# A change to a kernel

A Trainium2 kernel in raw Bass. Each change is traced through the code before it is run; then its result is given, and at the end why.

## The inputs

From the reference program:

~~~python
kernel_name = 'mk_gnn_ffn_d1_gnn_r8_21ac81'
~~~

The reference program's inputs, by name, type and shape:

~~~text
x: float32 [6250, 256]
src: int32 [206250]
dst: int32 [206250]
L0_gnn_W1: float32 [256, 256]
L0_gnn_b1: float32 [256]
L0_gnn_W2: float32 [256, 256]
L0_gnn_b2: float32 [256]
L0_ffn_Wr: float32 [256, 8]
L0_ffn_br: float32 [8]
L0_ffn_ln_g: float32 [8, 256]
L0_ffn_ln_b: float32 [8, 256]
L0_ffn_W1: float32 [8, 256, 1024]
L0_ffn_b1: float32 [8, 1024]
L0_ffn_W2: float32 [8, 1024, 256]
L0_ffn_b2: float32 [8, 256]
~~~

## The kernel

This version passes the check below. Parts that the changes do not touch are left out, as marked.

~~~python
import math
from contextlib import ExitStack
import concourse.bass as bass
from concourse import mybir
P = 128
D = 256
KF = D // P
NODES = 6250
BLOCKS = -(-NODES // P)
PAD_NODES = BLOCKS * P
ROWS = PAD_NODES + P
EDGES = 206250
EDGE_TILES = -(-EDGES // P)
WIN = 8
WINS = PAD_NODES // WIN
# ... lines 16 to 32 left out
fp16 = mybir.dt.float16
bf16 = mybir.dt.bfloat16
i32 = mybir.dt.int32
u16 = mybir.dt.uint16
ALU = mybir.AluOpType
ACT = mybir.ActivationFunctionType
AX = mybir.AxisListType
GRP = 13
GROUPS = EDGE_TILES // GRP
DIFFS = 6
HRING = 4
HTURNS = GROUPS // HRING
BANK = 512
RING = 4
U = 7
TURNS = BLOCKS // U
R = BLOCKS
LANES = 7
G = 3
ADJ_TURNS = BLOCKS
ADJ_ITEMS = ADJ_TURNS * R
BANKS = 4
COUNT_SCALE = 0.25
STEP = 2
BANK_ITEMS = 5
SPAN = BANK_ITEMS * STEP
BANKS_ALL = NODES // SPAN
COLS = -(-BANKS_ALL // P)
COL_ITEMS = BANK_ITEMS * P
ALL_ITEMS = COLS * COL_ITEMS
CELLS2 = STEP * BLOCKS
CHUNK = 4 * P
FOLDS = ((0, 2), (2, 4), (4, 5))
LANE_BANKS = 3
RING_BANKS = 4 * LANE_BANKS
SLOTS_R = RING_BANKS * BANK_ITEMS
SEEK_V = 3
FINE_V = 2
X_LOADS = 7
PAD_DST = 1 << 14
DENSE = 40
TAKEN = BLOCKS - DENSE
TAKE_MOST = 35
# ... lines 76 to 81 stand in the diff
TAKE_FROM, TAKE_END = 40, 505
TAKE_AT = [TAKE_FROM + i * (TAKE_END - TAKE_FROM) // len(TAKES) for i in range(len(TAKES))]
BANKS_D = DENSE * P // SPAN
COLS_D = BANKS_D // P
LAST = [(P * (b + 1) - 1) // SPAN for b in range(DENSE)]
FIRST_AT, FIRST_PARTS = 14, 6
assert FIRST_AT > LAST[0] + 1 and FIRST_AT + FIRST_PARTS < LAST[1] + BANKS
LAG_SUM, SUM_PARTS = 2, 10
LAG_COMBINE, LAG_HIGH, LAG_LOW = 12, 15, 28
X_EACH, X_RING = BLOCKS // X_LOADS, 2
XW_FIRST, XW_EACH = 17, 4
XW_LAST = XW_FIRST + (COLS - 1) * XW_EACH
LATE = BLOCKS - XW_LAST
LOW_LATER = 2
COL_BLOCKS = P * SPAN // P
PARTS = 5
ROW = D + EXPERTS
W_COLS = KF * HIDDEN
HELD = 4
W_EVERY = 3
TOP_ENDS = (8, 16, 24, 32, 40, 44, 49)
TOP_MOST = max(e - a for a, e in zip((0,) + TOP_ENDS, TOP_ENDS))
TOP_VALUE = 2048
VALUES = -(-PAD_NODES // TOP_VALUE)
LIST_RING = 4
ACT_VALUES, ACT_VALUES_LAST = 6, 4
M = 4
PAIR_TURNS = PAIRS // M
UNIT_COLS = PAIRS + -(-SINGLES // M) * M + 2
assert SINGLES >= EXPERTS and 2 * M < SINGLES + 1 and SINGLES <= 2 * M + 1
POOL_HOLDS = 3 * M + 3
assert NODES % SPAN == 0 and BLOCKS % X_LOADS == 0 and P % STEP == 0 and COLS + 2 <= X_LOADS
assert KF * HIDDEN == HB * D and TOP_ENDS[-1] == BLOCKS and VALUES * TOKEN_TILES <= BANK
assert W_EVERY * (2 * EXPERTS - 1) + 1 < BLOCKS
assert GROUPS * GRP == EDGE_TILES and HTURNS * HRING == GROUPS and TURNS * U == BLOCKS
assert R % LANES == 0 and G < BANKS and ITEMS <= ADJ_ITEMS and ADJ_ITEMS <= ITEM_COLS * P and PAIR_TURNS * M == PAIRS
PLAN_PARTS, PLAN = [], 0
for _places in (range(0, 17), range(17, 33), range(33, R)):
    _last = [min(_g + G, len(_places)) - 1 for _g in range(0, len(_places), G)]
    PLAN_PARTS.append((PLAN, _places, [_places[_j] for _j in _last]))
    PLAN += len(_places) + len(_last)
class Kernel:
    def __init__(self, nc, ctx, dram):
        self.nc, self.ctx, self.io = nc, ctx, dram
        self.top = (nc.sbuf_usable_end - BLOCKS * 2 * D * 2) // 64 * 64
    def sb(self, name, shape, dt):
        return self.ctx.enter_context(self.nc.sbuf_tensor(name, shape, dt))
    def dr(self, name, shape, dt):
        return self.nc.dram_tensor(name, shape, dt, kind="Internal").ap()
def local(nc, st, tag=""):
    def banks(name, shape, dt):
        n = -(-shape[1] // BANK) * BANK
        return st.enter_context(nc.psum_tensor(name + tag, [P, n], dt))[0:shape[0], 0:shape[1]]
# ... lines 135 to 142 left out
    return lambda name, shape, dt: st.enter_context(nc.sbuf_tensor(name + tag, shape, dt)), banks, sem
# ... lines 144 to 153 left out
def build_constants(k):
# ... lines 155 to 187 left out
    k.adj_in = [k.nc.alloc_semaphore(f"adj_in{q}") for q in range(ADJ_RING)]
    k.oh_at = (k.top - SLOTS_R * (P + CELLS2) * 2) // 64 * 64
    k.ring_at = (k.top - ADJ_RING * ADJ_HALF * P * 2) // 64 * 64
    k.adj_ring = nc.alloc_sbuf_tensor_at("adj_ring", [P, ADJ_RING, ADJ_HALF * P], fp16, offset=k.ring_at)
# ... lines 192 to 197 left out
ROW_ORDER = [r for n in range(BLOCKS) for r in rows_at(n)]
# ... lines 199 to 202 left out
ENDED = sorted(range(BLOCKS), key=lambda b: (DONE[b], b < DENSE))
PLACE = {b: i for i, b in enumerate(ENDED)}
def load_adj(k, eng, m):
    b, a = m // 2, m % 2 * ADJ_HALF
    n = min(ADJ_HALF, BLOCKS - a)
    eng.dma_start(k.adj_ring[:, m % ADJ_RING, 0:n * P], k.adj[b][:, a * P:(a + n) * P]).then_inc(k.adj_in[m % ADJ_RING], 16)
class Order:
    def __init__(self, taken):
        self.dense = DENSE if taken else BLOCKS
        self.slots = PARTS * self.dense
        done = {b: PARTS * b + PARTS - 1 for b in range(self.dense)}
        self.takes = {}
        begin = PARTS
        for g in range(BLOCKS - self.dense):
            end = PARTS * (1 + (g + 1) * (self.dense - 3) // TAKEN) + 1
            items = [i for i, (t, j) in enumerate(TAKES) if t == g]
            for i in items:
                self.takes[i] = begin + (i - items[0]) * (end + 1 - begin) // len(items)
            begin, done[self.dense + g] = end + 1, self.takes[items[-1]]
# ... lines 222 to 255 left out
def build_layer_one(k, gst):
# ... lines 257 to 259 left out
    k.rows = [own("rows0", [P, BLOCKS, 2 * D], fp16), nc.alloc_sbuf_tensor_at("rows1", [P, BLOCKS, 2 * D], fp16, offset=k.top)]
    xs = k.rows[1][:].bitcast(fp32)
    with ExitStack() as st:
        sb, pb, sem = local(nc, st)
        pool_of = k.rows[0][:].bitcast(i32).rearrange("p b d -> p (b d)")
# ... lines 265 to 321 left out
        code = spare[:, ALL_ITEMS:3 * ALL_ITEMS].bitcast(fp32).rearrange("p (c j e) -> p c j e", c=COLS, j=BANK_ITEMS)
        spare = spare[:, 3 * ALL_ITEMS:]
        to_lane = spare[:, 0:SPAN * P].rearrange("p (r n) -> p r n", r=SPAN)
        spare = spare[:, SPAN * P:]
        in_block = spare[:, 0:SPAN * COL_BLOCKS].rearrange("p (r b) -> p r b", r=SPAN)
        spare = spare[:, SPAN * COL_BLOCKS:]
        spread = spare[:, 0:SPAN * COLS * COL_BLOCKS].rearrange("p (r c b) -> p r c b", r=SPAN, c=COLS)
        below = oh_cell[:].rearrange("p r c -> p (r c)")[:, SLOTS_R * CELLS2 - ALL_ITEMS:]
        x_odd_at = k.oh_at + -(-2 * (2 * EDGE_TILES + 2 * COL_ITEMS) // 64) * 64
        x_odd = nc.alloc_sbuf_tensor_at("m_x_odd", [P, X_EACH, D], fp32, offset=x_odd_at)
        assert x_odd_at + X_EACH * D * 4 <= k.oh_at + 2 * (SLOTS_R * (P + CELLS2) - ALL_ITEMS)
        spare = oh_lane[:].rearrange("p r v -> p (r v)")
        junk_v, junk_a = (spare[:, n * EDGE_TILES:(n + 1) * EDGE_TILES].bitcast(bf16) for n in range(2))
        edges_h = spare[:, 2 * EDGE_TILES:2 * EDGE_TILES + 2 * COL_ITEMS].bitcast(i32).rearrange("p (j e) -> p j e", j=BANK_ITEMS)
        w = sb("m_w", [P, KF, D], fp32)
        brow = sb("m_b1", [P, D], fp32)
        x_even = sb("m_x_even", [P, TAKE_RING, D], fp32)
        x_bufs = (x_even, x_odd)
        act_in = sb("m_act_in", [P, 3, D], fp32)
        take_oh = sb("m_take_oh", [P, TAKE_HOTS * TAKE_GROUP, P], fp16)
        took = x_even[:].bitcast(fp16)
        assert nc.sbuf_base <= k.oh_at, nc.sbuf_base - k.oh_at
        ps = st.enter_context(nc.psum_tensor("mp", [P, BANKS * BANK], fp32))
        ps_o = [pb(f"mp_o{q}", [P, 2 * D], fp32) for q in range(2)]
        ps_x = [pb(f"mp_x{q}", [P, 2 * D], fp32) for q in range(2)]
        io_done, ones_done, signed_ready, below_ready, le_ready = (sem("m_" + x) for x in ("io", "ones", "signed", "below", "le_n"))
        (ids, step, heads_in, w_in, b_in, signs, tiles_ready, fine, first_ready, lanes_ready, codes_ready, t_done,
         t_copied, deg_ready, turn_ready, deg_t_done, rooted, dinv_ready, long_ready, long_done, fits_ready,
         var_ready, std_done, norm_ready, hi_done, lo_done) = (sem("m_" + x) for x in (
             "ids", "step", "heads_in", "w_in", "b_in", "signs", "tiles", "fine", "first", "lanes", "codes", "t_done",
             "t_copied", "deg", "turn", "deg_t", "rooted", "dinv", "long", "long_done", "fits", "var", "std",
             "norm", "hi", "lo"))
        (cells_ready, lane_ready, cell_ready, bank_done, emptied, looped, summed, half, agg_ready, act_ready,
         hi2_done, lo2_done, w_summed, w_ready, xw_done, xw_ready) = (sem("m_" + x) for x in (
             "cells", "lane_oh", "cell_oh", "bank", "emptied", "looped", "summed", "half", "agg", "act", "hi2", "lo2",
             "w_summed", "w_ready", "xw", "xw_ready"))
        valued, starts_sum, starts_ready, taken_in, take_ready, take_hot, take_used, rows0_out = (sem("m_" + x) for x in (
            "valued", "starts_sum", "starts", "taken_in", "take", "take_hot", "take_used", "rows0_out"))
        took_in = [sem(f"m_took{r}") for r in range(TAKE_RING)]
        xt_in = [sem(f"m_xt_in{g}") for g in range(X_LOADS)]
        x_in = [sem(f"m_x_in{g}") for g in range(X_LOADS)]
        chunk_in = [sem(f"m_chunk{c}") for c in range(COLS)]
        got = [sem(f"m_got{c}") for c in range(COLS)]
        stored = [sem(f"m_stored{q}") for q in range(2)]
        block = st.enter_context(nc.Block())
        ps_n = ps[:, 0:COLS * SPAN]
        ps_l = ps[0:1, BANK:BANK + 1]
        ps_starts = ps[:, 3 * BANK:3 * BANK + TAKEN]
        def bank(n):
            return ps[:, (n % BANKS) * BANK:(n % BANKS + 1) * BANK]
        def slot(n):
            return n % RING_BANKS * BANK_ITEMS
        def ps_late(b):
            return (ps_x[0], ps_x[1], ps_o[1])[(b - XW_LAST) % 3][:, 0:D]
        def dst_blocks(n):
            return sorted({n * SPAN // P, (n * SPAN + SPAN - 1) // P})
        def turned(b):
            g, o = b // X_EACH, b % X_EACH * P
            return xs[:, g * X_EACH:(g + 1) * X_EACH, :].rearrange("p b d -> p (b d)").rearrange(
                "p (c n) -> p c n", c=KF)[:, :, o:o + P]
        def halves(ap):
            return ap.rearrange("p (c n) -> p c n", c=KF)
        def xw_between(c):
            return range(XW_FIRST + (c - 1) * XW_EACH, XW_FIRST + c * XW_EACH)
        def at_lag(n, lag):
            return [b for b in ENDED if DONE[b] + lag == n]
        def copies(c):
            return 2 * len(FOLDS) * (c + 1) if c < COLS_D else 2 * len(FOLDS) * COLS_D + len(FOLDS)
        def ps_sum(b):
            return ps_o[b % 2] if b < DENSE else ps_x[(b - DENSE) % 2]
        STEPS = max(DONE) + LAG_LOW + 1
        @block.sync
        def _(sp):
            with nc.allow_non_contiguous_dma(reason="the first edge of each tile"):
                sp.dma_start(heads, k.io["heads"][None, :].to_broadcast([P, EDGE_TILES])).then_inc(heads_in, 16)
            sp.dma_start(w[:], k.io["L0_gnn_W1"].rearrange("(c p) n -> p c n", p=P)).then_inc(w_in, 16)
            def load_turned(g):
                o, n = g * X_EACH * P, X_EACH * P
                sp.dma_start(xs[:, g * X_EACH:(g + 1) * X_EACH, :].rearrange("p b d -> p (b d)").rearrange("p (c n) -> p c n", c=KF),
                             k.io["x_turned"][:, o:o + n].rearrange("(c p) n -> p c n", p=P)).then_inc(xt_in[g], 16)
            def load_x(g):
                n = X_EACH
                if g >= X_RING:
                    sp.wait_ge(norm_ready, (g - X_RING + 1) * X_EACH)
                sp.dma_start(x_bufs[g % X_RING][:, 0:n, :],
                             k.io["x"][g * n * P:(g + 1) * n * P, :].rearrange("(b p) d -> p b d", p=P)).then_inc(x_in[g], 16)
            load_turned(0)
            load_x(0)
            load_turned(1)
            load_x(1)
# ... lines 412 to 431 left out
            def together():
                def store_rows(g):
                    n = BLOCKS // X_LOADS
                    sp.wait_ge(lo_done, last_row(g) + 1)
                    sp.dma_start(k.rows_d[0][g * n * P:(g + 1) * n * P, :].rearrange("(b p) d -> p b d", p=P),
                                 k.rows[0][:, g * n:(g + 1) * n, :]).then_inc(rows0_out, 16)
# ... lines 438 to 452 left out
                for n in range(STEPS):
# ... lines 454 to 456 left out
                    if n == BANKS_D:
                        sp.wait_ge(bank_done, BANKS_D)
# ... lines 459 to 462 left out
                    for b in at_lag(n, LAG_LOW):
                        sp.wait_ge(lo2_done, PLACE[b] + 1)
                        sp.dma_start(k.rows_d[1][b * P:(b + 1) * P, :], k.rows[1][:, b, :]).then_inc(k.rows1_out, 16)
# ... lines 466 to 471 left out
        def _(pool):
# ... lines 473 to 501 left out
            def loop(b):
                pool.wait_ge(emptied, LAST[b] + 1)
# ... lines 504 to 510 left out
            def together():
                takes = iter(range(len(TAKES)))
                i = next(takes)
                for n in range(STEPS):
# ... lines 515 to 521 left out
                    while i is not None and n >= (TAKE_FROM - 12 if i < TAKE_RING else TAKE_AT[i - TAKE_RING]):
                        take(i)
                        i = next(takes, None)
# ... lines 525 to 527 left out
        def _(dve):
# ... lines 529 to 652 left out
            def lows(rows):
                for r in rows:
                    dve.wait_ge(hi_done, ROW_PLACE[r] + 1)
                    src = turned(r) if r < XW_LAST else halves(ps_late(r))
                    nc.vector.scalar_tensor_tensor(halves(k.rows[0][:, r, D:2 * D]), src, scale_in[:, r:r + 1],
                                                   halves(k.rows[0][:, r, 0:D]), ALU.mult, ALU.subtract).then_inc(lo_done, 1)
            def combine(b):
                i = PLACE[b]
                q = i % 3
                dve.wait_ge(summed, i + 1)
                if i >= 3:
                    dve.wait_ge(lo2_done, i - 2)
# ... lines 665 to 672 left out
            def low_half(b):
                i = PLACE[b]
                dve.wait_ge(hi2_done, i + 1)
                nc.vector.tensor_tensor(k.rows[1][:, b, D:2 * D], act_in[:, i % 3, :], k.rows[1][:, b, 0:D],
                                        ALU.subtract).then_inc(lo2_done, 1)
            def takes():
# ... lines 679 to 695 left out
            def together():
                dve.wait_ge(b_in, 16)
                for n in range(STEPS):
                    if n < BANKS_D:
                        if n % LANE_BANKS == 0:
                            m = min(LANE_BANKS, BANKS_D - n)
# ... lines 702 to 724 left out
                    if n == 4:
                        dve.wait_ge(taken_in, 16 * TAKEN)
                        takes()
# ... lines 728 to 738 left out
        def _(pe):
# ... lines 740 to 766 left out
            def weigh(*blocks):
                for b in blocks:
# ... lines 769 to 771 left out
                    for c in range(KF):
                        mm = nc.tensor.matmul(ps_o[b % 2][:, 0:D], turned(b)[:, c, :], w[:, c, :], start=c == 0, stop=c == KF - 1)
# ... lines 774 to 794 left out
            for r in range(SPAN):
                mm = nc.tensor.matmul(ps_o[0][:, 0:COLS * COL_BLOCKS], to_lane[:, r, :], spread[:, r].rearrange("p c b -> p (c b)"),
# ... lines 797 to 805 left out
            def sum_part(b, part, parts):
                q = b % 2
                order = [s for s in ROW_ORDER if s != b] + [b]
                if part == 0:
                    if b >= 2:
                        pe.wait_ge(agg_ready, PLACE[b - 2] + 1)
                    pe.wait_ge(emptied, LAST[b] + 1)
                if b == 0:
                    pe.wait_ge(lo_done, ROW_PLACE[order[(part + 1) * BLOCKS // parts - 1]] + 1 if part < parts - 1 else BLOCKS)
                for i in range(part * BLOCKS // parts, (part + 1) * BLOCKS // parts):
                    s = order[i]
                    if s == b:
                        pe.wait_ge(looped, b + 1)
                    mm = nc.tensor.matmul(ps_o[q], counts[:, q, s, :], k.rows[0][:, s, :], start=i == 0, stop=i == BLOCKS - 1)
                if part == parts - 1:
                    mm.then_inc(summed, 1)
            def take(i):
                g, j = TAKES[i]
                b, r, h = DENSE + g, i % TAKE_RING, i // TAKE_GROUP
                if j == 0 and g >= 2:
                    pe.wait_ge(agg_ready, PLACE[b - 2] + 1)
                if i % TAKE_GROUP == 0:
                    pe.wait_ge(take_hot, h + 1)
                pe.wait_ge(took_in[r], 16 * (i // TAKE_RING + 1))
                nc.tensor.matmul(ps_sum(b), take_oh[:, h % TAKE_HOTS * TAKE_GROUP + i % TAKE_GROUP, :], took[:, r, :], start=j == 0,
                                 stop=False).then_inc(take_used, 1)
                if i + 1 == len(TAKES) or TAKES[i + 1][0] > g:
                    nc.tensor.matmul(ps_sum(b), k.ident_h[:], k.rows[0][:, b, :], start=False, stop=True).then_inc(summed, 1)
            def together():
                pe.wait_ge(t_copied, copies(COLS - 1))
                for n in range(max(DONE) + 1):
                    if n < BANKS_D:
                        if n % LANE_BANKS == 0:
                            pe.wait_ge(lane_ready, n // LANE_BANKS + 1)
                            pe.wait_ge(cell_ready, n // LANE_BANKS + 1)
                        if n >= BANKS:
                            pe.wait_ge(emptied, n - BANKS + 1)
                        for i in range(BANK_ITEMS):
                            mm = nc.tensor.matmul(bank(n)[:, i * CELLS2:(i + 1) * CELLS2], oh_lane[:, slot(n) + i, :],
                                                  oh_cell[:, slot(n) + i, :], start=True, stop=True)
                        mm.then_inc(bank_done, 1)
                    if n < LATE:
                        weigh_late(XW_LAST + n)
                    if FIRST_AT <= n < FIRST_AT + FIRST_PARTS:
                        sum_part(0, n - FIRST_AT, FIRST_PARTS)
                    for i, at in enumerate(TAKE_AT):
                        if at == n:
                            take(i)
                    for b in range(1, DENSE):
# ... lines 855 to 860 stand in the diff
        def _(act):
            act.wait_ge(ones_done, 1)
            nc.scalar.activation(k.held_act[:], k.ones[:, 0:1], ACT.Sign)
            act.wait_ge(cells_ready, 1)
            act.wait_ge(heads_in, 16)
            for c in range(SEEK_V, COLS):
                if c > SEEK_V:
                    act.wait_ge(signs, c - SEEK_V)
                nc.scalar.activation(junk_a, heads, ACT.Sign, bias=aim_neg[:, c, 0:1],
                                     accum_out=cnt[:, c:c + 1]).then_inc(signs, 1)
            act.wait_ge(signs, COLS - SEEK_V)
            def refine(c):
                act.wait_ge(chunk_in[c], 16)
                for j in range(FINE_V, BANK_ITEMS):
                    o = (j - FINE_V) * CHUNK
                    if c:
                        act.wait_ge(fine, (BANK_ITEMS - FINE_V) * (c - 1) + j - FINE_V + 1)
                    nc.scalar.activation(junk_a[:, o:o + CHUNK], chunk[:, c, :], ACT.Sign, bias=aim_neg[:, c, j:j + 1],
                                         accum_out=over[:, c, j - FINE_V:j - FINE_V + 1]).then_inc(fine, 1)
            def keep(*blocks):
                for b in blocks:
                    act.wait_ge(xw_done, b + 1)
                    nc.scalar.activation(turned(b), halves(ps_o[b % 2][:, 0:D]), ACT.Copy).then_inc(xw_ready, 1)
            refine(0)
            refine(1)
            keep(0, 1)
            refine(2)
            keep(2, 3)
            refine(3)
            keep(4, 5)
            refine(4)
            keep(*range(6, XW_FIRST))
            for c in range(COLS):
                beside = list(xw_between(c + 1)) if c + 1 < COLS else []
                if c == 4:
                    act.wait_ge(io_done, 8)
                    act.wait_ge(first_ready, COLS)
                    for g in range(TAKEN):
                        a, o = divmod((DENSE + g) * P, P * SPAN)
                        part, j = o // SPAN, o % SPAN // STEP
                        nc.scalar.activation(start_val[:, g:g + 1], first[:, a, j:j + 1], ACT.Copy,
                                             scale=k.ident[:, part:part + 1]).then_inc(valued, 1)
# ... lines 903 to 921 left out
            nc.scalar.activation(root[:], ps_o[0][:, 0:BLOCKS], ACT.Sqrt, bias=k.ones[:, 0:1]).then_inc(rooted, 1)
            def empty(n):
                act.wait_ge(bank_done, n + 1)
                items = bank(n)[:, 0:BANK_ITEMS * CELLS2].rearrange("p (a h d) -> p h a d", a=BANK_ITEMS, d=STEP)
                first_dst = n * SPAN
                for b in dst_blocks(n):
                    q = b % 2
                    if b >= 2 and b * P >= first_dst:
                        act.wait_ge(stored[q], 16 * (b // 2))
                        act.wait_ge(summed, PLACE[b - 2] + 1)
# ... lines 932 to 935 left out
                last.then_inc(emptied, 1)
            def together():
                for n in range(STEPS):
                    if n < BANKS_D:
# ... lines 940 to 942 left out
                    for r in rows_at(n):
# ... lines 944 to 947 left out
                        nc.scalar.activation(halves(k.rows[0][:, r, 0:D]), turned(r) if r < XW_LAST else halves(ps_late(r)), ACT.Copy,
                                             scale=scale_in[:, r:r + 1]).then_inc(hi_done, 1)
                    for b in at_lag(n, LAG_HIGH):
                        act.wait_ge(act_ready, PLACE[b] + 1)
                        nc.scalar.activation(k.rows[1][:, b, 0:D], act_in[:, PLACE[b] % 3, :], ACT.Copy).then_inc(hi2_done, 1)
            act.wait_ge(fits_ready, 1)
            choose(k, nc.scalar, together)
def build_general_tables(k, gst):
# ... lines 956 to 963 left out
    with ExitStack() as st:
        sb, pb, sem = local(nc, st)
        spare = k.rows[0][:].bitcast(i32).rearrange("p b d -> p (b d)")
        dst = spare[:, 0:EDGE_TILES]
        part = spare[:, 1 * EDGE_TILES:1 * EDGE_TILES + EDGE_TILES]
# ... lines 969 to 1028 left out
        def _(dve):
            def apart():
# ... lines 1031 to 1036 left out
                link(nc.vector.tensor_single_scalar(part[:], dst[:], 7, ALU.arith_shift_right))
                link(nc.vector.tensor_copy(hi[:], part[:]))
                link(nc.vector.tensor_single_scalar(part[:], dst[:], P - 1, ALU.bitwise_and))
                nc.vector.tensor_scalar(minus_lo[:], part[:], -1.0, None, ALU.mult).then_inc(minus_ready, 1)
                link(nc.vector.tensor_copy(lo[:], part[:]))
# ... lines 1042 to 1143 left out
        def _(pool):
            def apart():
# ... lines 1146 to 1151 left out
                for c in range(ITEM_COLS):
                    if c >= 4:
                        pool.wait_ge(cell_ready, c - 3)
                    for rows, name in ((rows_s, "src"), (rows_d, "dst")):
                        pool.indirect_dma_start(
                            out=rows[:, c % 4, :], out_offset=None, in_=k.io[name].rearrange("(t e) -> t e", e=P),
# ... lines 1158 to 1160 left out
        def _(pe):
            def apart():
# ... lines 1163 to 1182 left out
                for c in range(ITEM_COLS):
                    for j, rows, ready in ((0, rows_l, lane_ready), (1, rows_c, cell_ready)):
# ... lines 1185 to 1187 left out
                        nc.tensor.transpose(ps_t[(2 * c + j) % 4][:], rows[:, c % 4, :], k.ident[:]).then_inc(t_done, 1)
            apart()
def build_general_rows(k):
    nc = k.nc
    xs = k.rows[1][:].bitcast(fp32)
    with ExitStack() as st:
# ... lines 1194 to 1205 left out
        def _(dve):
# ... lines 1207 to 1211 left out
            def apart():
# ... lines 1213 to 1218 left out
                for b in range(BLOCKS):
                    hi, lo = k.rows[0][:, b, 0:D], k.rows[0][:, b, D:2 * D]
# ... lines 1221 to 1231 left out
def build_general_adjacency(k):
    nc = k.nc
    with ExitStack() as st:
# ... lines 1235 to 1241 left out
        ps = st.enter_context(nc.psum_tensor("jp", [P, BANKS * BANK], fp32))
        (iota_done, cells_ready, lane_ready, cell_ready, item_done, emptied, zeroed, block_ready, zeros_set, looped, held) = (
            sem("j_" + x) for x in ("iota", "cells", "lane", "cell", "item", "emptied", "zeroed", "block", "zeros", "looped", "held"))
        stored = [sem(f"j_stored{q}") for q in range(2)]
        block = st.enter_context(nc.Block())
        def bank(j):
            return ps[:, (j % BANKS) * BANK:(j % BANKS) * BANK + CELLS]
# ... lines 1249 to 1286 left out
        def _(pe):
            regs = [nc.tensor.alloc_register(f"j_plan{m}") for m in range(max(len(b) + len(w) for _, b, w in PLAN_PARTS))]
            def items(i, q, uses, first):
                for base, places, waits in PLAN_PARTS:
                    n = len(places) + len(waits)
                    nc.tensor.load(regs[0:n], k.plan[0:1, bass.ds(i * PLAN + base, n)])
                    banks = [nc.tensor.snap(g, min_val=0, max_val=(BANKS - 1) * BANK) for g in regs[0:len(places)]]
                    begun = [nc.tensor.snap(g, min_val=1, max_val=WINS) for g in regs[len(places):n]]
                    for j, r in enumerate(places):
                        if r % LANES == 0:
                            pe.wait_ge(lane_ready, i * (R // LANES) + (r // LANES + 1))
                        if j % G == 0:
                            pe.wait_ge(zeroed, begun[j // G])
                        pe.wait_ge(cell_ready, i * R + r + 1)
                        nc.tensor.matmul(ps[:, bass.ds(banks[j], CELLS)], oh_lane[:, r, :], oh_cell[:, r, :],
# ... lines 1302 to 1306 left out
        def _(act):
            regs = [nc.scalar.alloc_register(f"j_end{m}") for m in range(BLOCK_WINS)]
            def empty(i, q, uses, first):
# ... lines 1310 to 1313 left out
                def zero(j):
                    act.wait_ge(emptied, i * BLOCK_WINS + (j + 1))
                    nc.scalar.activation(bank(j), zeros[:], ACT.Copy).then_inc(zeroed, 1)
                for j in range(BLOCK_WINS):
                    act.wait_ge(item_done, ends[j])
                    nc.scalar.activation(counts[:, q, :, j * WIN:(j + 1) * WIN],
                                         bank(j).rearrange("p (h d) -> p h d", d=WIN), ACT.Copy,
                                         scale=COUNT_SCALE).then_inc(emptied, 1)
# ... lines 1322 to 1325 left out
            def apart():
                act.wait_ge(zeros_set, 1)
                for j in range(BANKS):
                    nc.scalar.activation(bank(j), zeros[:], ACT.Copy).then_inc(zeroed, 1)
# ... lines 1330 to 1341 left out
def build_general_layer(k):
    nc = k.nc
    with ExitStack() as st:
# ... lines 1345 to 1353 left out
        ps_o = [pb(f"p_o{i}", [P, 2 * D], fp32) for i in range(2)]
# ... lines 1355 to 1358 left out
        adj_in = [sem(f"_adj_in{q}") for q in range(2)]
        block = st.enter_context(nc.Block())
        WEIGHTS = 32
        rows = k.rows[0]
        @block.sync
        def _(sp):
            def body():
                sp.dma_start(w[:], k.io["L0_gnn_W1"].rearrange("(c p) n -> p c n", p=P)).then_inc(w_in, 16)
                sp.dma_start(brow[:], k.io["L0_gnn_b1"][None, :].to_broadcast([P, D])).then_inc(w_in, 16)
                for b in range(BLOCKS):
# ... lines 1369 to 1371 left out
                    sp.dma_start(adj[:, q, :], k.adj[b]).then_inc(adj_in[q], 16)
            body()
        @block.tensor
        def _(pe):
            def sum_part(b, part):
                q = b % 2
                if part == 0:
                    pe.wait_ge(adj_in[q], 16 * (b // 2 + 1))
                    if b >= 2:
                        pe.wait_ge(agg_ready, b - 1)
                for s in range(part * BLOCKS // PARTS, (part + 1) * BLOCKS // PARTS):
                    mm = nc.tensor.matmul(ps_o[q], adj[:, q, s * P:(s + 1) * P], rows[:, s, :], start=s == 0,
                                          stop=s == BLOCKS - 1)
                if part == PARTS - 1:
# ... lines 1386 to 1400 left out
            def body():
                pe.wait_ge(w_in, WEIGHTS)
                for b in range(BLOCKS + 1):
                    for part in range(PARTS):
                        if b < BLOCKS:
                            sum_part(b, part)
                        if part == 1 and 1 <= b <= BLOCKS:
                            turn_over(b - 1)
                        if part == 2 and 1 <= b <= BLOCKS:
# ... lines 1410 to 1412 left out
        def _(act):
# ... lines 1414 to 1418 left out
            def body():
                for b in range(BLOCKS):
# ... lines 1421 to 1423 left out
                    nc.scalar.activation(k.rows[1][:, b, 0:D], pre[:, q, :], ACT.Copy).then_inc(hi_done, 1)
            body()
        @block.vector
        def _(dve):
            def combine(b):
# ... lines 1429 to 1433 left out
                nc.vector.tensor_scalar(agg[:, q, :], ps_o[q][:, 0:D], d, None, ALU.mult).then_inc(half, 1)
                dve.wait_ge(half, b + 1)
                nc.vector.scalar_tensor_tensor(agg[:, q, :], ps_o[q][:, D:2 * D], d, agg[:, q, :], ALU.mult,
                                               ALU.add).then_inc(agg_ready, 1)
            def body():
                dve.wait_ge(w_in, WEIGHTS)
                for b in range(BLOCKS):
# ... lines 1441 to 1448 left out
                    nc.vector.tensor_tensor(k.rows[1][:, b, D:2 * D], pre[:, q, :], k.rows[1][:, b, 0:D],
                                            ALU.subtract).then_inc(lo_done, 1)
            body()
def build_layer_two(k, order):
    nc = k.nc
    with ExitStack() as st:
# ... lines 1455 to 1464 left out
        adj = k.adj_ring
# ... lines 1466 to 1491 left out
        gate = sb("_gate", [P, 2, BLOCKS], fp32)
        dense = sb("_dense", [P, BLOCKS, EXPERTS], fp32)
        assert nc.sbuf_base <= k.ring_at, nc.sbuf_base - k.ring_at
        late_at = [-(-(k.w_back_at + HELD * 4 * W_COLS * 2 + EXPERTS * D * 4) // 64) * 64]
        def late(name, shape, dt):
            o = late_at[0]
            n = math.prod(shape[1:]) * (2 if dt in (fp16, bf16) else 4)
            late_at[0] = o + -(-n // 64) * 64
            assert late_at[0] <= k.top + BLOCKS * 2 * D * 2
            return nc.alloc_sbuf_tensor_at(name + k.tag, shape, dt, offset=o)
        ranks = late("o_inner", [P, BLOCKS, EXPERTS], fp32)
        tot = late("o_tot", [P, EXPERTS, BLOCKS], fp32)
        cum = late("o_cum", [P, EXPERTS, BLOCKS], fp32)
        going = late("o_going", [P, EXPERTS, BLOCKS], fp32)
        cnt = late("o_cnt", [P, EXPERTS], fp32)
        cnt_i = late("o_cnt_i", [P, EXPERTS], i32)
        tiles_i = late("o_tiles_i", [P, 2, EXPERTS], i32)
        tiles = late("o_tiles", [P, 2, EXPERTS], fp32)
        apart = late("o_apart", [P, 2, EXPERTS], fp32)
        ends = late("o_ends", [P, 2, EXPERTS], fp32)
        ends_at = late("o_ends_at", [P, EXPERTS], fp32)
        begin = late("o_begin", [P, 2, EXPERTS], fp32)
        begin_at = late("o_begin_at", [P, EXPERTS], fp32)
        single = late("o_single", [P, 1], fp32)
        shift = late("o_shift", [P, EXPERTS], fp32)
        past = late("o_past", [P, BLOCKS, EXPERTS], fp32)
        single_end = late("o_single_end", [1, EXPERTS], fp32)
        unit_at = late("o_unit_at", [1, UNITS], fp32)
        in_pair = late("o_in_pair", [1, UNITS], fp32)
        slot_f = late("o_slot_f", [P, 2, BLOCKS], fp32)
        place = late("o_slot", [P, 2, BLOCKS], i32)
        part_i = late("o_part_i", [P, 2, 2, BLOCKS], i32)
        tile_b = late("o_tile_b", [P, BLOCKS, 2, 2], bf16)
        value_h = late("o_value_h", [P, BLOCKS, 2, 2], fp16)
        lane_s = late("o_lane", [P, BLOCKS, 2, 2], bf16)
        le = late("o_le", [1, 2, UNITS, EXPERTS - 1], fp32)
        te = late("o_te", [1, 2, UNITS], fp32)
        tile_row = late("o_tile_row", [P, TOKEN_TILES], bf16)
        oh_lane = late("o_oh_lane", [P, LIST_RING, 2 * U, P], fp16)
        oh_tile = late("o_oh_tile", [P, LIST_RING, 2 * U, TOKEN_TILES], fp16)
        found = late("o_found", [P, VALUES, TOKEN_TILES], fp32)
        total = late("o_total", [P, TOKEN_TILES], fp32)
        unused = late("o_unused", [P, TOKEN_TILES], fp32)
        value_base = late("o_value_base", [P, VALUES, TOKEN_TILES], fp32)
        ps_o = [pb(f"p_o{i}", [P, 2 * D], fp32) for i in range(2)]
        ps_a = pb("p_a", [P, D], fp32)
        ps_h = pb("p_h", [P, D], fp32)
        ps_g = [pb(f"p_g{i}", [P, 2 * D], fp32) for i in range(2)]
        ps_s = pb("p_s", [P, BANK], fp32)
        ps_in = ps_s[:, 0:BLOCKS * EXPERTS]
        ps_s = ps_s[:, 0:(2 * KF + HB) * EXPERTS]
        ps_tot = pb("p_tot", [P, BLOCKS * EXPERTS], fp32)
        ps_v = ps_o[0][:, 0:VALUES * TOKEN_TILES]
        (w_in, summed, half, agg_ready, agg_t_done, agg_copied, h_done, pre_ready, x2_ready, step,
         var_ready, root, xn_ready, logit, zero_set, zero_out) = (
            sem("_" + s) for s in ("w_in", "summed", "half", "agg", "agg_t", "agg_copied", "h", "pre", "x2",
                                    "step", "var", "root", "xn", "logit", "zero_set",
                                    "zero_out"))
        w_split, agg_low = sem("_w_split"), sem("_agg_low")
        wr_in, eps_set = sem("_wr_in"), sem("_eps_set")
        raw_in, w_hi, w_lo, w_out, small_in, small_t, top, gap_ready, exp_done, gates_ready, gates_out = (
            sem("_" + s) for s in ("raw_in", "w_hi", "w_lo", "w_out", "small_in", "small_t", "top", "gap", "exp", "gates",
                                    "gates_out"))
        base_set, both_ready, routed, pre_done, w_back, lanes_ready, hot_ready, tiles_ready, rest_ready, turn_done = (
            sem("o_" + x) for x in ("base", "both", "s", "pre", "w_back", "lanes", "hot", "tiles", "rest", "turn"))
        adj_in = k.adj_in
        took_in = [sem(f"_took_in{r}") for r in range(TAKE_RING)]
        half_used, take_hot, take_used = (sem("_" + s) for s in ("half_used", "take_hot", "take_used"))
        x_in = [sem(f"_x_in{q}") for q in range(2)]
        x2_out = [sem(f"_x2_out{q}") for q in range(2)]
        xn_out = [sem(f"_xn_out{q}") for q in range(2)]
        block = st.enter_context(nc.Block())
        STEPS = 2
        CHOOSE_LATER = 4
        WEIGHTS = 32
        LOADS = 2 * EXPERTS
        FIRST_OUT = 2 * HELD
        rows = k.rows[1]
        begins = (0,) + TOP_ENDS[:-1]
        def last_of(o, n):
            return max(o.place[b] for b in range(begins[n], TOP_ENDS[n]))
        def rank(o, n):
            return sum(last_of(o, m) < last_of(o, n) for m in range(len(TOP_ENDS)))
        def weigh_at(o, n):
            return choose_at(o, n) + 2
        def act_values(n):
            return ACT_VALUES if n < TURNS - 1 else ACT_VALUES_LAST
        def choose_at(o, n):
            return o.product[last_of(o, n)] + (2 if rank(o, n) == len(TOP_ENDS) - 1 else CHOOSE_LATER)
        def ps_sum(o, b):
            return ps_o[b % 2] if b < o.dense else ps_g[(b - o.dense) % 2]
# ... lines 1583 to 1587 left out
        def _(pool):
# ... lines 1589 to 1632 left out
            def program(o):
                for slot in range(o.end):
                    if slot == o.product[-1]:
                        list_constants()
                    for i in o.takes:
                        if slot == (0 if i < TAKE_RING else o.takes[i - TAKE_RING] + 1):
# ... lines 1639 to 1645 left out
            program(order)
# ... lines 1647 to 1650 left out
        def _(sp):
# ... lines 1652 to 1657 left out
                n = EXPERTS * KF
                sp.dma_start(gb_rows[0:n, :], k.io["L0_ffn_ln_g"].rearrange("e (c p) -> (e c) p", p=P)).then_inc(small_in, 16)
                sp.dma_start(gb_rows[n:2 * n, :], k.io["L0_ffn_ln_b"].rearrange("e (c p) -> (e c) p", p=P)).then_inc(small_in, 16)
                sp.dma_start(b1_rows, k.io["L0_ffn_b1"].rearrange("e (c p) -> (e c) p", p=P)).then_inc(small_in, 16)
            def next_adj(o, m):
                if m < ADJ_RING and o.takes:
                    return
                if m >= ADJ_RING and (m - ADJ_RING) % 2 == 0:
                    sp.wait_ge(half_used, (m - ADJ_RING) // 2 + 1)
                elif m >= ADJ_RING:
                    sp.wait_ge(summed, o.place[(m - ADJ_RING) // 2] + 1)
                load_adj(k, sp, m)
            def program(o):
                def load_x(i):
                    b, q = o.blocks[i], i % 2
                    if i >= 2:
                        sp.wait_ge(x2_ready, i - 1)
                    sp.dma_start(x[:, q, :], k.io["x"][b * P:(b + 1) * P, :]).then_inc(x_in[q], 16)
                    if i == 1:
                        small()
                for slot in range(o.end):
                    for m in range(2 * o.dense):
                        if slot == max(PARTS * (m - ADJ_RING + 1) // 2, 0):
                            next_adj(o, m)
                    for i in range(BLOCKS):
                        if slot == (0 if i < 2 else o.product[i - 2] + 3):
                            load_x(i)
            program(order)
            def load_back(e):
                sp.dma_start(k.w[:, e].rearrange("p m h n -> p (m h n)"), k.w_parts[e - HELD]).then_inc(w_back, 16)
            sp.wait_ge(w_out, 16 * (LOADS - FIRST_OUT))
            load_back(HELD)
            sp.wait_ge(summed, BLOCKS)
            sp.dma_start(k.b2[:], k.io["L0_ffn_b2"][None, :, :].to_broadcast([P, EXPERTS, D])).then_inc(w_back, 16)
            for q in range(2):
                sp.wait_ge(x2_out[q], 16 * ((BLOCKS + 1 - q) // 2))
                sp.wait_ge(xn_out[q], 16 * ((BLOCKS + 1 - q) // 2))
            sp.wait_ge(gates_out, 16 * len(TOP_ENDS))
            for e in range(HELD + 1, EXPERTS):
                load_back(e)
            sp.wait_ge(w_back, 16 * (EXPERTS - HELD + 1))
        @block.tensor
        def _(pe):
# ... lines 1701 to 1707 stand in the diff
                    mm = nc.tensor.matmul(ps_o[b % 2], adj[:, m % ADJ_RING, at:at + P], rows[:, s, :], start=s == 0,
                                          stop=s == BLOCKS - 1)
                    if s == ADJ_HALF - 1:
                        mm.then_inc(half_used, 1)
                if part == PARTS - 1:
                    mm.then_inc(summed, 1)
            def take(o, i):
                g, j = TAKES[i]
                b, r, h = o.dense + g, i % TAKE_RING, i // TAKE_GROUP
                if j == 0 and g >= 2:
                    pe.wait_ge(agg_ready, o.place[b - 2] + 1)
                if i % TAKE_GROUP == 0:
                    pe.wait_ge(take_hot, h + 1)
                pe.wait_ge(took_in[r], 16 * (i // TAKE_RING + 1))
                nc.tensor.matmul(ps_sum(o, b), take_oh[:, h % 2 * TAKE_GROUP + i % TAKE_GROUP, :], took[:, r, :], start=j == 0,
                                 stop=False).then_inc(take_used, 1)
                if i + 1 == len(TAKES) or TAKES[i + 1][0] > g:
                    nc.tensor.matmul(ps_sum(o, b), k.ident_h[:], rows[:, b, :], start=False, stop=True).then_inc(summed, 1)
            def turn_over(b):
                pe.wait_ge(agg_ready, b + 1)
                if b:
                    pe.wait_ge(agg_copied, b)
                    pe.wait_ge(agg_low, b)
                for c in range(KF):
                    mm = nc.tensor.transpose(ps_a[:, c * P:(c + 1) * P], agg[:, b % 2, c * P:(c + 1) * P], k.ident[:])
                mm.then_inc(agg_t_done, 1)
            def product(b):
                pe.wait_ge(agg_copied, b + 1)
                pe.wait_ge(agg_low, b + 1)
                if b:
                    pe.wait_ge(pre_ready, b)
                else:
                    pe.wait_ge(w_split, 2)
                n = 0
                for c in range(KF):
                    for xh, wh in ((0, 0), (0, 1), (1, 0)):
                        mm = nc.tensor.matmul(ps_h, agg_t[:, b % 2, xh, c * P:(c + 1) * P], w_parts[:, wh, c, :], start=n == 0,
                                              stop=n == 3 * KF - 1)
                        n += 1
                mm.then_inc(h_done, 1)
            def small():
                pe.wait_ge(small_in, 48)
                n = 2 * KF * EXPERTS
                nc.tensor.transpose(ps_s[:, 0:n], gb_rows, k.ident[0:n, 0:n])
                nc.tensor.transpose(ps_s[:, n:], b1_rows, k.ident[0:HB * EXPERTS, 0:HB * EXPERTS]).then_inc(small_t, 1)
            def program(o):
                for slot in range(o.product[-1] + 1):
                    b, part = divmod(slot, PARTS)
                    if b < o.dense:
                        sum_part(o, b, part)
                    for i in o.takes:
                        if o.takes[i] == slot:
# ... lines 1760 to 1764 left out
                    if slot == 3 * PARTS - 1:
                        small()
            program(order)
# ... lines 1768 to 1786 left out
        def _(act):
# ... lines 1788 to 1828 left out
            program(order)
# ... lines 1830 to 1839 left out
        def _(dve):
# ... lines 1841 to 1945 left out
            def program(o):
# ... lines 1947 to 1965 left out
                for slot in range(o.end):
# ... lines 1967 to 1971 left out
                    for h, a, m in take_groups():
                        if o.takes and slot == (0 if h < 2 else o.takes[a - TAKE_GROUP - 1] + 1):
                            take_one_hots(h, a, m)
                    if slot == 3 * PARTS:
# ... lines 1976 to 1991 left out
            program(order)
# ... lines 1993 to 2073 left out
def build_experts(k):
    nc = k.nc
    SPLITS = ((0, 0), (0, 1), (1, 0))
    HBANKS = HB * PAIR // BANK
    PER_BANK = HB // HBANKS
    YR = 4
    with ExitStack() as st:
        sb, pb, sem = local(nc, st, k.tag)
        stage = sb("f_stage", [P, 2 * M], i32)
        to = sb("f_to", [P, 2 * M], i32)
# ... lines 2084 to 2091 left out
        ps_h = [pb(f"fp_h{b}", [P, BANK], fp32) for b in range(HBANKS)]
# ... lines 2093 to 2121 left out
        def _(pool):
# ... lines 2123 to 2130 left out
            def additions(n, m, begun):
                for s in range(2):
                    i = (2 * m + s) % (2 * M)
                    pool.wait_ge(y_ready, done(n, m, s))
                    if begun or s:
# ... lines 2136 to 2193 left out
        def _(pe):
            regs = registers(k, nc.tensor, "f_pe", M + 1)
            def transposes(n, m, begun):
                for s in range(2):
                    i = (2 * m + s) % (2 * M)
                    pe.wait_ge(got[i], n * 16 + (32 if m == M else 16))
                    if begun:
# ... lines 2201 to 2204 left out
            def first_product(n, m, ex, begun):
# ... lines 2206 to 2208 left out
                for b in range(HBANKS):
                    if begun:
# ... lines 2211 to 2220 left out
            def second_product(n, m, ex, begun):
                q = m % 2
                for s in range(2):
                    if begun:
# ... lines 2225 to 2298 left out
        def _(act):
            regs = registers(k, nc.scalar, "f_act", M + 2)
            def affine(n, m, ex, begun):
                act.wait_ge(x_t, done(n, m, 1))
                if begun:
# ... lines 2304 to 2361 left out
        def _(dve):
            regs = registers(k, nc.vector, "f_dve", M + 2)
            def split(n, m, ex, begun):
                q = m % 2
                for s in range(2):
                    i = (2 * m + s) % (2 * M)
                    part = slice(s * P, (s + 1) * P)
# ... lines 2369 to 2373 left out
                    if begun:
                        dve.wait_ge(up, bank_done(n, m, HBANKS - 1, 2))
                    nc.vector.tensor_copy(xt[:, q, 0, :, part], src).then_inc(x_hi, 1)
                    dve.wait_ge(x_hi, done(n, m, s))
                    nc.vector.tensor_tensor(xt[:, q, 1, :, part], src, xt[:, q, 0, :, part], ALU.subtract).then_inc(x_lo, 1)
            def result(n, m, ex, begun):
                for s in range(2):
                    r = (2 * m + s) % YR
                    dve.wait_ge(down, done(n, m, s))
                    if begun:
# ... lines 2384 to 2391 left out
            def turn(n, first, last):
# ... lines 2393 to 2395 left out
                for m in range(M):
# ... lines 2397 to 2403 left out
                    for b in range(HBANKS):
                        part = slice(b * PER_BANK, (b + 1) * PER_BANK)
                        dve.wait_ge(act_done, bank_done(n, m, b))
                        nc.vector.tensor_copy(hh[:, q, 0, part], h32[:, part]).then_inc(h_hi, 1)
                        dve.wait_ge(h_hi, bank_done(n, m, b))
                        nc.vector.tensor_tensor(hh[:, q, 1, part], h32[:, part], hh[:, q, 0, part],
# ... lines 2410 to 2422 left out
            def halves_single(i):
                u = PAIRS + i
                dve.wait_ge(down, tiles_through(u - 2))
                for b in range(HBANKS):
                    part = slice(b * PER_BANK, (b + 1) * PER_BANK)
                    dve.wait_ge(act_done, unit_banks(u, b))
                    nc.vector.tensor_copy(hh[:, u % 2, 0, part, 0:P], h32[:, part, 0:P]).then_inc(h_hi, 1)
                    dve.wait_ge(h_hi, unit_banks(u, b))
                    nc.vector.tensor_tensor(hh[:, u % 2, 1, part, 0:P], h32[:, part, 0:P], hh[:, u % 2, 0, part, 0:P],
# ... lines 2432 to 2455 left out
def build(nc, io):
    with ExitStack() as ctx:
# ... lines 2458 to 2469 left out
        with nc.Else():
            with ExitStack() as gst:
                k.rows[0] = gst.enter_context(nc.sbuf_tensor("rows0_general", [P, BLOCKS, 2 * D], fp16))
# ... lines 2473 to 2479 left out
def build_rest(k, o):
    nc = k.nc
    k.tag = "" if o.takes else "_general"
    with ExitStack() as kst:
# ... lines 2484 to 2490 left out
        kst.enter_context(nc.sbuf_tensor("w_back" + k.tag, half, fp16))
        kst.enter_context(nc.sbuf_tensor("b2_held" + k.tag, [P, EXPERTS, D], fp32))
# ... lines 2493 to 2518 left out
~~~

## The check

Each version is built for the chip and then run in the instruction-level simulator with its race detector on. The run must end, and the outputs must be finite and agree with the reference within bounds. A version can fail by a data race, a semaphore race, a deadlock, NaN or inf, wrong values, a read of memory that it has not written, or a refusal by the build. The simulator fills memory that was never written with NaN and refuses most reads of bytes that still belong to an earlier tile.

## Change 1, to the kernel above

~~~diff
--- before.py
+++ after.py
@@ -76,6 +76,7 @@
 TAKE_LAST = 31
 TAKES = [(g, j) for g in range(TAKEN) for j in range(TAKE_MOST if g < TAKEN - 1 else TAKE_LAST)]
 TAKE_RING, TAKE_GROUP = 8, 5
+BEGUN = 12
 TAKE_HOTS, HOT_LAG = 3, 10
 ADJ_HALF, ADJ_RING = (BLOCKS + 1) // 2, 3
 TAKE_GROUPS = -(-len(TAKES) // TAKE_GROUP)
@@ -855,6 +856,11 @@
                         part = n - LAST[b] - LAG_SUM
                         if 0 <= part < SUM_PARTS:
                             sum_part(b, part, SUM_PARTS)
+                pe.wait_ge(k.adj_in[0], 16)
+                pe.wait_ge(emptied, BANKS_D)
+                pe.wait_ge(lo2_done, max(PLACE[s] for s in range(BEGUN)) + 1)
+                for s in range(BEGUN):
+                    nc.tensor.matmul(bank(0), k.adj_ring[:, 0, s * P:(s + 1) * P], k.rows[1][:, s, :], start=s == 0, stop=False)
             pe.wait_ge(fits_ready, 1)
             choose(k, nc.tensor, together)
         @block.scalar
@@ -1701,7 +1707,8 @@
             def sum_part(o, b, part):
                 if part == 0 and b >= 2:
                     pe.wait_ge(agg_ready, o.place[b - 2] + 1)
-                for s in range(part * BLOCKS // PARTS, (part + 1) * BLOCKS // PARTS):
+                begun = BEGUN if b == 0 and o.takes else 0
+                for s in range(max(part * BLOCKS // PARTS, begun), (part + 1) * BLOCKS // PARTS):
                     m, at = 2 * b + s // ADJ_HALF, s % ADJ_HALF * P
                     if at == 0:
                         pe.wait_ge(adj_in[m % ADJ_RING], 16 * (m // ADJ_RING + 1))
~~~

### Trace

1. Hunks in order.
 - Hunk 1 adds `BEGUN = 12`.
 - Hunk 2 appends three waits (`k.adj_in[0]`, `emptied`, `lo2_done`) and 12 matmuls to layer one's PE `together`. They read `adj_ring` slot 0 and `k.rows[1]`, and write `bank(0)` of `mp`.
 - Hunk 3 makes layer two's `sum_part` skip sources 0..11 of block 0 when `o.takes` is set. This touches `ps_o[0]` and the `adj_in[0]` wait.

2. Is `bank(0)` the memory that layer two calls `ps_o[0]`? Layer one takes `mp` (4 banks), then `ps_o` (2) and `ps_x` (2): all 8 banks, so nothing else was held. Layer two takes `ps_o` (2), `ps_a`, `ps_h`, `ps_g` (2), `ps_s`, `ps_tot`: also 8, with `p_o0` first. `mp` and `p_o0` are each first from an empty PSUM, so with addresses growing upward both start at bank 0. `bank(0)` is `ps[:, 0:512]`, 512 fp32, the same width as `[P, 2 * D]`. The allocator itself is not printed. `nc.sbuf_base` checked against upper offsets suggests upward growth for SBUF.

3. Is bank 0 free when the early group starts? BANKS_D = 40·128/10 = 512. Its last count matmul there is n = 508, and `empty(508)` reads it on ACT. `pe.wait_ge(emptied, BANKS_D)` demands 512, after every `empty`. It cannot hang: block 39's sum already waits `LAST[39] + 1` = 5119//10 + 1 = 512. In the tail, `combine` reads `ps_o` or `ps_x` through `ps_sum`, at banks 4 to 7. `ps_late` uses those banks too, so no engine meets PE in bank 0.

4. Are the row operands written? Each row of `k.rows[1]` gets its high half on ACT (`hi2_done`). DVE's `low_half` waits `hi2_done` at i + 1 before incrementing `lo2_done`. Blocks are handled in `ENDED` order, so `max(PLACE[s]) + 1` covers all 12 blocks, both halves. Those steps need `summed` from products PE has already issued, so PE waiting at its loop's end closes no cycle.

5. Who loads slot 0 before the PE wait? Layer two's `next_adj` returns for `m < ADJ_RING and o.takes`, so slots 0 to 2 must come from elsewhere. In layer one's sync loop, `if n == BANKS_D` waits `bank_done` for 512, which fits freeing the one-hot area under the ring. The load lines are left out. If they follow that wait, SP needs nothing that waits on the new matmuls. `load_adj(k, eng, 0)` raises `adj_in[0]` by 16, and 16 is the full count. Columns 0..1535 lie inside the 25·128 = 3200 loaded.

6. Run layer two's block 0, with BLOCKS 49 and PARTS 5. Part 0 is `range(12, 9)`, empty; outside the loop `mm` is used only at part 4, so it is not missed. Part 1 runs 12..18, part 2 runs 19..28, and part 4 ends at 48 with `stop`. Sources 0..11 come early and 12..48 here, each once. `start=s == 0` never fires here, so the early start is the only one.

7. The skipped s = 0 also skips the `adj_in[0]` wait at 16. Is slot 0 then read unguarded? PE itself passed that wait in layer one, so its knowledge carries over. s = 25 still waits on `adj_in[1]`. s = 24 still raises `half_used`, and the reload m = 3 waits for `half_used` 1. By the Trainium skill's TensorE page matmuls complete in program order, so the early reads are finished too. The increment to 32 therefore cannot meet the earlier wait for 16.

8. Does the partial sum survive between the blocks? The Trainium skill's PSUM page says a start clears bits only in its own bank and quadrants, and that data and bits persist. Besides `sum_part`, the printed layer-two writers use `ps_g` and `ps_s`; `turn_over` and `product` use `ps_a` and `ps_h`. `ps_o[1]` is block 1. Block 2's start in `ps_o[0]` waits on `agg_ready` for block 0. `ps_v` aliases `ps_o[0]`, but belongs to the list built late. Nothing printed clears bank 0.

9. The general path: `o.takes` is empty, so `begun` is 0 and the loop is the old one. Operands are fp16 in SBUF, 128 stationary columns and 512 moving, output one bank: legal for TensorE.

10. No fault was found. The riskiest access is layer two's first accumulation onto bank 0 under a new tensor name, closed by `ps_o` being the first PSUM allocation and by the unique `start=s == 0`. What remains is the unprinted load position and allocator. The forecast is a pass.

Verdict before the run: it passes the check (chance of passing: 84 in 100).

### Result

The version read memory that it had not written, or went out of bounds.

~~~text
RuntimeError: Attempt to read data for psum tensor rp_o0 (id: 6) accessed memory that's potentially conflicting with
  - mp (line 345, 
~~~

## Trying a fix

The message refuses a PSUM read made through `rp_o0` (id 6), because those bytes still belong to `mp`; it is cut after `line 345`. `rp_o0` is likely layer two's `ps_o[0]`, whose printed name is `p_o0`. Hunk 2 writes sources 0..11 into `bank(0)`, a slice of `mp`. Hunk 3 drops them from block 0, so its first matmul in `ps_o[0]` is s = 12 with `start=False`. That matmul accumulates, and so reads what `mp` wrote. Before the change s = 0 overwrote first through layer two's own tensor. A shared address is not enough: the early sum and every later access must go through one tensor. A separate tensor held over both layers would need a ninth bank. Layer two can instead keep the slice of `mp`, with `p_o0` still reserving the bank.

~~~diff
--- before.py
+++ after.py
@@ -366,4 +366,5 @@
         stored = [sem(f"m_stored{q}") for q in range(2)]
         block = st.enter_context(nc.Block())
+        k.begun_sum = ps[:, 0:BANK]
         ps_n = ps[:, 0:COLS * SPAN]
         ps_l = ps[0:1, BANK:BANK + 1]
@@ -1548,4 +1549,6 @@
         ps_s = ps_s[:, 0:(2 * KF + HB) * EXPERTS]
         ps_tot = pb("p_tot", [P, BLOCKS * EXPERTS], fp32)
+        if order.takes:
+            ps_o[0] = k.begun_sum
         ps_v = ps_o[0][:, 0:VALUES * TOKEN_TILES]
         (w_in, summed, half, agg_ready, agg_t_done, agg_copied, h_done, pre_ready, x2_ready, step,
~~~

Block 0 now accumulates through the tensor that holds its first twelve products, and `ps_v` and the even blocks below `o.dense` follow the same handle, so no access to bank 0 mixes names. The general order keeps its own tensor. The bank total stays at eight. The new risk is the use of `mp` after its context has closed, together with the unprinted allocator placing `p_o0` in bank 0. A fault in the unprinted ring loads could also still be hidden. A pass is more likely than not. Chance of passing: 71 in 100.

The patched version passed the check.

The run confirms that one tensor for both halves of the sum satisfies the check. If `p_o0` starts at bank 0, as the pass suggests, the patch leaves every address, matmul and wait as it was: it quiets the check over the same program (not run on a chip). It gives up nothing of the change. The reading of `rp_o0` as `p_o0` was an inference; a patch that replaces only that handle passed. The try's "every later access must go through one tensor" is stricter than the rule: what follows a fresh overwrite under the new name need not share the old one, as the passing kernel shows.

## Why change 1 failed

The rule is the printed check's: it refuses most reads of bytes that still belong to an earlier tile, even where the new tensor sits at the same address. A matmul that accumulates counts as such a read. In the passing kernel s = 0 ran with `start` true in layer two and overwrote the bank under the new name before anything was added. On a chip data and bits persist, by the Trainium skill's PSUM page, so if both tensors start at bank 0 the objection is the checker's alone (not run).

The trace in hindsight. Step 2 asked whether `bank(0)` is "the memory that layer two calls `ps_o[0]`" and settled it by address only. Step 8 took the hardware rule, that data and bits persist, as enough for the check. Step 10 named the access as riskiest, "under a new tensor name", and closed it with bank order. Who last wrote those bytes under the new name was answerable: nobody, once `start=s == 0` is skipped. Step 2 also drew upward growth from an SBUF assert, which says nothing of PSUM; the message bears out an overlap, and the patched version's pass suggests bank 0.

To carry over. When an accumulation begun under one PSUM tensor is continued under another allocated later, check that both go through the same tensor: equal addresses do not satisfy a checker that tracks which tensor owns the bytes. The same holds for most reads under a new tensor of bytes that only an earlier one wrote.
